# A change to a kernel

A Trainium2 kernel in raw Bass. Each change is traced through the code before it is run; then its result is given, and at the end why.

## The inputs

From the reference program:

~~~python
kernel_name = 'mk_xattn_ffn_d1_seqx_r4_1a51a3'
~~~

The reference program's inputs, by name, type and shape:

~~~text
x: float32 [4, 512, 512]
ctx_2048: float32 [4, 512, 512]
L0_xattn_Wh: float32 [4, 128, 128]
L0_xattn_wg_w: float32 [512, 512]
L0_xattn_wo_w: float32 [512, 512]
L0_xattn_gn_gamma: float32 [512]
L0_xattn_gn_beta: float32 [512]
L0_ffn_Wg: float32 [16, 512]
L0_ffn_W1: float32 [16, 352, 512]
L0_ffn_W3: float32 [16, 352, 512]
L0_ffn_W2: float32 [16, 512, 352]
L0_ffn_Ws1: float32 [704, 512]
L0_ffn_Ws3: float32 [704, 512]
L0_ffn_Ws2: float32 [512, 704]
~~~

## The kernel

This version passes the check below. Parts that the changes do not touch are left out, as marked.

~~~python
from contextlib import ExitStack
import concourse.bass as bass
from concourse import mybir
ALU = mybir.AluOpType
ACT = mybir.ActivationFunctionType
F32 = mybir.dt.float32
F32R = mybir.dt.float32r
BF16 = mybir.dt.bfloat16
I32 = mybir.dt.int32
U32 = mybir.dt.uint32
AX = mybir.AxisListType.X
P = 128
B, S, D = 4, 512, 512
H, HD = 4, 128
KT = D // P
ST = S // P
Q = 32
NQ = P // Q
TOK = B * S
NT = TOK // P
E, G, TOPG, TOPK = 16, 4, 2, 4
# ... lines 22 to 27 stand in the diff
GR = 4
NW = E + N_SHARED
W13 = KT * 2 * INTER
WCOL = W13 + IC * D
NR = TOK * TOPK // P + E
NRP = NR + 4
PIECE = WCOL // NT
WRUN = 8
LN_EPS, GN_EPS = 1e-5, 1e-3
SENTINEL = -9.0
# ... lines 38 to 68 left out
def stream(eng, phases, aheads, ring, ramp=2):
    most, least = max(aheads), min(aheads)
    starts = [sum(ph[0] for ph in phases[:i]) for i in range(len(phases) + 1)]
    def peeled(s):
        for i, ahead in enumerate(aheads):
            for p, (tiles, looped, fns, each_pass) in enumerate(phases):
                t = s + ahead - starts[p]
                if 0 <= t < tiles and fns[i]:
                    fns[i](t, t % ring, t // ring)
    at = -max(0, most)
    for p, (tiles, looped, fns, each_pass) in enumerate(phases):
        lo = starts[p] + min(max(0, ramp - least), tiles)
        hi = max(lo, starts[p] + tiles - max(0, most))
        hi = hi - (hi - lo) % ring if looped else lo
        while at < lo:
            peeled(at)
            at += 1
        if hi > lo:
            with eng.Fori(0, (hi - lo) // ring) as j:
                if each_pass:
                    each_pass(j)
                for u in range(ring):
                    for i, ahead in enumerate(aheads):
                        t = lo - starts[p] + u + ahead
                        if fns[i]:
                            fns[i](ring * j + t, t % ring, j + t // ring)
            at = hi
    while at < starts[-1] - min(0, least):
        peeled(at)
        at += 1
def xattn_moe(nc, x, heads, wg, wo, gn, wr, wexp, tables, qdecay, out):
    outer = ExitStack()
    with outer:
        def psum(name, shape, dt):
            return outer.enter_context(nc.psum_tensor(name, shape, dt))
        def sem(name):
            return outer.enter_context(nc.semaphore(name))
# ... lines 106 to 109 left out
        res = keep("res", [P, NT * D], F32)
# ... lines 111 to 116 left out
        with ExitStack() as front:
            wg_hi = front.enter_context(nc.sbuf_tensor("wg_hi", [P, KT, D], F32R))
            wg_lo = front.enter_context(nc.sbuf_tensor("wg_lo", [P, KT, D], F32R))
        with ExitStack() as early:
# ... lines 121 to 129 left out
            gate_out = sb1("gate_out", [P, 2, D], F32)
            w_sum, v_sum = gate_out[:, 0, :], gate_out[:, 1, :]
            wg_sb = sb1("wg_sb", [P, KT, D], F32)
            xq = sb1("xq", [P, XR, D], F32)
        with ExitStack() as late:
            late.enter_context(nc.sbuf_tensor("heads_keep", [P, KT * D + B * S + 2 * HCOL + AT_COL + HD + H * S + B + 2 * D], F32))
            wo_hi = late.enter_context(nc.sbuf_tensor("wo_hi", [P, KT, D], F32R))
            wo_lo = late.enter_context(nc.sbuf_tensor("wo_lo", [P, KT, D], F32R))
# ... lines 138 to 143 left out
        with ExitStack() as mid:
            def sb2(name, shape, dt):
                return mid.enter_context(nc.sbuf_tensor(name, shape, dt))
            o_sb = sb2("o_sb", [P, NT, D], F32)
            xin = sb2("xin", [P, 2, D], F32)
            gin = sb2("gin", [P, 2, D], F32)
            xr = sb2("xr", [P, 2, D], F32)
# ... lines 151 to 153 left out
            gn_sb = sb2("gn_sb", [P, 2, D], F32)
            wr_sb = sb2("wr_sb", [P, KT, E], F32)
            zero = sb2("zero", [P, D], F32)
# ... lines 157 to 162 left out
        def sb3(name, shape, dt):
            return keep(name, shape, dt)
        xg = sb3("xg", [P, XG, D], F32)
        xhi = sb3("xhi", [P, 2, KT * P], F32R)
        xlo = sb3("xlo", [P, 2, KT * P], F32R)
        sg = sb3("sg", [P, INTER], F32)
        hx = sb3("hx", [P, IC * P], F32)
        hhi = sb3("hhi", [P, IC * P], F32R)
        hlo = sb3("hlo", [P, IC * P], F32R)
        ysb = sb3("ysb", [P, 2, D], F32)
        scat = sb3("scat", [P, XR, D], F32)
        wo_sb = raw[:, 1, 0:KT * D].rearrange("p (k n) -> p k n", k=KT)
        gath = raw[:, :, :].rearrange("p a n -> p (a n)")[:, 0:GR * TOPK * D].rearrange("p (r k n) -> p r k n", r=GR, k=TOPK)
        rmax = sb3("rmax", [P, 2, NT], F32)
        score = sb3("score", [P, NT, E], F32)
        gsc = sb3("gsc", [P, NT, G], F32)
        gcmp = sb3("gcmp", [P, 2, NT, G * G], F32)
        gkeep = sb3("gkeep", [P, NT, G], F32)
        masked = sb3("masked", [P, NT, E], F32)
        top8 = sb3("top8", [P, NT, 8], F32)
        top8i = sb3("top8i", [P, NT, 8], U32)
        top8f = sb3("top8f", [P, NT, 8], F32)
        onehot = sb3("onehot", [P, NT, TOPK * E], F32)
        sel = sb3("sel", [P, NT * E], BF16)
        self32 = sb3("self32", [P, NT, E], F32)
        tcmp = sb3("tcmp", [P, E * E], F32)
        ntile = sb3("ntile", [P, 2, E], F32)
        slot = sb3("slot", [P, NT * E], F32)
        pick = sb3("pick", [P, NT, TOPK * E], F32)
        slotf = sb3("slotf", [P, NT * TOPK], F32)
        sloti = sb3("sloti", [P, NT * TOPK], I32)
        ecmp = sb3("ecmp", [1, NR, E], F32)
        tabf = sb3("tabf", [1, NRP + E], F32)
# ... lines 196 to 205 stand in the diff
        w1_loaded = [sem(f"w1_loaded{c}") for c in range(KT)]
        x_loaded = [sem(f"x_loaded{r}") for r in range(XR)]
        cbf_ready, zero_ready, zeroed = sem("cbf_ready"), sem("zero_ready"), sem("zeroed")
        s1_stats, s1_aggr, s1_std, s1_rstd, s1_xn = (sem(f"s1_{n}") for n in ("stats", "aggr", "std", "rstd", "xn"))
        s1_tr = sem("s1_tr")
        s1_xT, s1_xlo, s1_xnT = sem("s1_xT"), sem("s1_xlo"), sem("s1_xnT")
        wg_high, wg_low, warm = sem("wg_high"), sem("wg_low"), sem("warm")
        s1_mm = sem("s1_mm")
        s1_gate = sem("s1_gate")
# ... lines 215 to 227 left out
        b_tr, b_xT, r_mm, r_ready = (sem(n) for n in ("b_tr", "b_xT", "r_mm", "r_ready"))
        xn_stored = [sem(f"xn_stored{p}") for p in range(2)]
        rt, rt_exp, rt_sel, rt_mm, rt_slots, rt_done = (sem(n) for n in ("rt", "rt_exp", "rt_sel", "rt_mm", "rt_slots", "rt_done"))
        raw_loaded = [sem(f"raw_loaded{p}") for p in range(2)]
        first_hi, first_lo, w_hi = (sem(n) for n in ("first_hi", "first_lo", "w_hi"))
        w13_ready, w2_ready = sem("w13_ready"), sem("w2_ready")
        xg_loaded = [sem(f"xg_loaded{r}") for r in range(XG)]
        x_tr = sem("x_tr")
        x_hi, x_lo = sem("x_hi"), sem("x_lo")
# ... lines 237 to 242 stand in the diff
        scattered = [sem(f"scattered{r}") for r in range(XR)]
        gathered = [sem(f"gathered{r}") for r in range(GR)]
        comb = sem("comb")
        out_stored = [sem(f"out_stored{p}") for p in range(2)]
        block = outer.enter_context(nc.Block())
        def hold(eng, sem, value):
            if type(value) is not int:
                value = eng.snap(eng.to_reg(value))
            eng.wait_ge(c_loaded, 16)
            eng.wait_ge(sem, value)
        def rows(dram, t):
            return dram[bass.ds(t * P, P), :]
        @block.sync
        def _(sp):
            sp.dma_start(xq[:, 0, :], rows(x, 0)).then_inc(x_loaded[0], 16)
            sp.dma_start(const[:, :], tables).then_inc(c_loaded, 16)
            sp.dma_start(xq[:, 1, :], rows(x, 1)).then_inc(x_loaded[1], 16)
            for c in range(KT):
                sp.dma_start(wg_sb[:, c, :], wg[c * P:(c + 1) * P, :]).then_inc(w1_loaded[c], 16)
            def load_x(t, r, turn):
                if type(t) is int and t < 2:
                    return
                sp.wait_ge(s1_tr, t + 1)
                sp.dma_start(xq[:, r, :], rows(x, t)).then_inc(x_loaded[r], 16)
            def store_gate(t, r, turn):
                p = r % 2
                sp.wait_ge(s1_gate, 2 + t + 1)
                sp.dma_start(rows(gate_d, t), gate_out[:, p, :]).then_inc(gate_stored[p], 16)
            pipeline(sp, NT, [(3, load_x), (-2, store_gate)], ring=XR)
            sp.dma_start(wo_sb, wo.rearrange("(k p) n -> p k n", p=P)).then_inc(w3_loaded, 16)
            sp.dma_start(gn_sb[:, :, :], gn[None, :, :].to_broadcast([P, 2, D])).then_inc(w3_loaded, 16)
            sp.dma_start(wr_sb[:, :, :], wr.rearrange("(k p) n -> p k n", p=P)).then_inc(w3_loaded, 16)
            sp.wait_ge(zero_ready, 1)
            for c in range(NR // 8):
                sp.dma_start(xslot_d[c * 8 * P:(c + 1) * 8 * P, :].rearrange("(p r) n -> p r n", p=P),
                             zero[:, None, :].to_broadcast([P, 8, D])).then_inc(zeroed, 16)
            for p in range(2):
                sp.wait_ge(gate_stored[p], 16 * (NT // 2))
            def load_gate(t, r, turn):
                if type(t) is not int or t >= 2:
                    sp.wait_ge(a_tr, t - 1)
                sp.dma_start(gin[:, r % 2, :], rows(gate_d, r * ST + turn)).then_inc(gate_loaded[r % 2], 16)
            def load_x3(t, r, turn):
                if type(t) is not int or t >= 2:
                    sp.wait_ge(x1_ready, t - 1)
                sp.dma_start(xin[:, r % 2, :], rows(x, r * ST + turn)).then_inc(x3_loaded[r % 2], 16)
            def store_xn(t, r, turn):
                sp.wait_ge(xn_ready, t + 1)
                sp.dma_start(rows(xn_d, t), xr[:, r % 2, :]).then_inc(xn_stored[r % 2], 16)
            def load_tile(base, src):
                def fn(t, r, turn):
                    sp.wait_ge(x_tr, base + t + 1)
                    blocks = rows(src, t).rearrange("(c i) (q n) -> i q c n", i=Q, q=NQ)
                    for q in range(NQ):
                        sp.dma_start(xg[q * Q:(q + 1) * Q, r, :].rearrange("i (c n) -> i c n", c=NQ),
                                     blocks[:, q, :, :]).then_inc(xg_loaded[r], 16)
                return fn
            def first_tiles(t, p, half):
                if type(t) is int and t == NT - 2:
                    sp.wait_ge(gated, XG)
                    for r in range(XG):
                        sp.wait_ge(xn_stored[r % 2], 16 * (r // 2 + 1))
                        load_tile(0, xn_d)(r, r, 0)
            pipeline(sp, NT, [(2, load_gate), (-2, store_xn), (1, load_x3), (0, first_tiles)], ring=B)
            for p in range(2):
                sp.wait_ge(xn_stored[p], 16 * (NT // 2))
            sp.wait_ge(r_ready, NT)
# ... lines 310 to 319 stand in the diff
                sp.dma_start(rows(out, r * ST + turn), x1[:, t, :]).then_inc(out_stored[r % 2], 16)
            def load_scat(t, r, turn):
                if type(t) is not int or t >= XR:
                    sp.wait_ge(scattered[r], 16 * TOPK * turn)
                sp.dma_start(scat[:, r, :], rows(xn_d, t)).then_inc(scat_loaded[r], 16)
# ... lines 325 to 332 stand in the diff
        def _(pool):
            def load_head(h):
                pool.wait_ge(s_mm, ST * (h - 1))
                pool.dma_start(head_in[:, h % 2, :], heads[h, :, :]).then_inc(head_loaded[h % 2], 16)
            def load_quarter(h, q):
                cols = slice(HCOL // 4 * q, HCOL // 4 * (q + 1))
                pool.dma_start(head_in[:, h, cols], heads[h, :, cols]).then_inc(head_loaded[h], 16)
            pool.memset(zero[:, :], 0.0).then_inc(zero_ready, 1)
            pool.wait_ge(c_loaded, 16)
            pool.tensor_copy(cbf[:, :, :], const[:, C_UP:C_UP + 2 * P].rearrange("p (a n) -> p a n", a=2)).then_inc(cbf_ready, 1)
# ... lines 343 to 348 left out
            pool.dma_start(raw[:, 0, :].rearrange("p (a n) -> p a n", a=WRUN), wexp[0].rearrange("a p n -> p a n")).then_inc(raw_loaded[0], 16)
            def diagonals(h, p, half):
                for j in range(ST):
                    pool.wait_ge(at_max, ST * h + j + 1)
                    blk = at_sb[:, AT_OFF[j]:AT_OFF[j] + P]
                    pool.affine_select(out=blk, in_=blk, compare_op=ALU.is_ge, fill=0.0, base=0,
# ... lines 355 to 359 left out
            def split(o, p, half, before):
                up, down = slice(0, W13), slice(W13, WCOL)
                hold(pool, raw_loaded[p], 16 * (half + 1))
                hold(pool, mm1, 2 + before)
                pool.tensor_copy(whi[:, p, up], raw[:, p, up]).then_inc(w_hi, 1)
                hold(pool, w_hi, 2 * o - 3)
                pool.tensor_tensor(wlo[:, p, up], raw[:, p, up], whi[:, p, up].bitcast(F32), ALU.subtract).then_inc(w13_ready, 1)
                hold(pool, mm2, before)
                pool.tensor_copy(whi[:, p, down], raw[:, p, down]).then_inc(w_hi, 1)
                hold(pool, w_hi, 2 * o - 2)
                pool.tensor_tensor(wlo[:, p, down], raw[:, p, down], whi[:, p, down].bitcast(F32), ALU.subtract).then_inc(w2_ready, 1)
            def next_raw(o, p):
                hold(pool, w13_ready, o + 1)
                hold(pool, w2_ready, o + 1)
                pool.dma_start(raw[:, p, :].rearrange("p (a n) -> p a n", a=WRUN), wexp[bass.ds(o + 2, 1), :, :, :].rearrange("e a p n -> p (e a) n")).then_inc(raw_loaded[p], 16)
            def affine(t, p, half):
                hold(pool, o_normed, t + 1)
                pool.tensor_tensor(o_sb[:, bass.ds(t, 1), :], o_sb[:, bass.ds(t, 1), :], gn_sb[:, 0:1, :], ALU.mult).then_inc(o_gamma, 1)
                hold(pool, o_gamma, t + 1)
                pool.tensor_tensor(o_sb[:, bass.ds(t, 1), :], o_sb[:, bass.ds(t, 1), :], gn_sb[:, 1:2, :], ALU.add).then_inc(o_beta, 1)
            pool.wait_ge(wo_low, KT)
            pool.dma_start(raw[:, 1, :].rearrange("p (a n) -> p a n", a=WRUN), wexp[1].rearrange("a p n -> p a n")).then_inc(raw_loaded[1], 16)
# ... lines 382 to 389 stand in the diff
                    pool.wait_ge(scattered[(t - 2) % XR], 16 * TOPK * ((t - 2) // XR + 1))
                for k in range(TOPK):
                    pool.indirect_dma_start(
                        out=xslot_d, out_offset=bass.IndirectOffsetOnAxis(ap=sloti[:, t * TOPK + k:t * TOPK + k + 1], axis=0),
                        in_=scat[:, t % XR, :], in_offset=None).then_inc(scattered[t % XR], 16)
            pool.wait_ge(first_lo, 2 * NT)
            pool.dma_start(raw[:, 1, :].rearrange("p (a n) -> p a n", a=WRUN), wexp[3].rearrange("a p n -> p a n")).then_inc(raw_loaded[1], 16)
            pool.wait_ge(w13_ready, 2)
            pool.wait_ge(w2_ready, 2)
            pool.wait_ge(rt_done, 1)
            def tiles_through(o):
                return pool.value_load(order[0:1, bass.ds(o + NRP - 2, 1)], min_val=NT, max_val=NT + NR)
# ... lines 402 to 407 left out
            for p in range(2):
                pool.wait_ge(y_stored[p], 16 * (NR // 2))
            pool.wait_ge(w2_ready, NW)
            for t in range(NT):
                if t >= GR:
                    pool.wait_ge(comb, TOPK * (t - GR + 1))
                for k in range(TOPK):
                    pool.indirect_dma_start(
                        out=gath[:, t % GR, k, :], out_offset=None, in_=yslot_d,
                        in_offset=bass.IndirectOffsetOnAxis(ap=sloti[:, t * TOPK + k:t * TOPK + k + 1], axis=0)).then_inc(gathered[t % GR], 16)
        @block.scalar
        def _(act):
# ... lines 420 to 438 left out
            def relu_1(t, p, half):
                act.wait_ge(s1_mm, 2 + t + 1)
                if type(t) is not int or t >= 2:
                    act.wait_ge(gate_stored[p], 16 * half)
                act.activation(gate_out[:, p, :], ps[:, 2 + p, :], ACT.Relu).then_inc(s1_gate, 1)
            def wg_first(t, p, half):
                if type(t) is int and t == 0:
# ... lines 446 to 468 left out
            def norm_o(t):
                act.wait_ge(o_rstd, t // B + 1 if type(t) is int else ST)
# ... lines 471 to 480 left out
            def norm_ahead(t, p, half):
                if type(t) is not int or t >= B:
                    norm_o(t)
            act.wait_ge(raw_loaded[0], 16)
            def first_high(slot):
                def fn(t, p, half):
                    if slot and type(t) is int and t == 0:
# ... lines 488 to 490 left out
            def evac_a(t, p, half):
                act.wait_ge(a_tr, t + 1)
                if type(t) is not int or t >= 2:
                    act.wait_ge(a_mm, t - 1)
                act.activation(xT[:, p, :, :], ps[:, p, :], ACT.Copy).then_inc(a_xT, 1)
            def evac_b(t, p, half):
                act.wait_ge(b_tr, t + 1)
                if type(t) is not int or t >= 2:
# ... lines 499 to 506 left out
            def silu_g(base):
                def fn(t, p, half):
                    act.wait_ge(mm1, 2 + base + t + 1)
                    act.wait_ge(h_ready, base + t)
                    act.activation(sg[:, :], ps[:, 2, 0:INTER], ACT.Silu).then_inc(silu, 1)
                return fn
            def x_high(base):
                def fn(t, p, half):
                    act.wait_ge(x_tr, XG + base + t + 1)
                    act.wait_ge(mm1, base + t + 1)
                    act.activation(xhi[:, p, :], ps[:, p, :], ACT.Copy).then_inc(x_hi, 1)
                return fn
            def h_high(base):
                def fn(t, p, half):
                    act.wait_ge(h_tr, base + t + 1)
                    act.wait_ge(mm2, base + t)
                    act.activation(hhi[:, :], ps[:, 4, 0:IC * P], ACT.Copy).then_inc(h_hi, 1)
                return fn
            def y_evac(t, p, half):
                act.wait_ge(mm2, NT + t + 1)
                if type(t) is not int or t >= 2:
# ... lines 528 to 535 stand in the diff
            pe.sem_inc(s1_mm, 2)
            pe.sem_inc(mm1, 2)
            pe.wait_ge(c_loaded, 16)
            def transposes(dst, src, n, done):
                for k in range(n):
                    mm = pe.transpose(dst[:, k * P:(k + 1) * P], src[:, k * P:(k + 1) * P], ident)
                mm.then_inc(done, 1)
            def tr_1(t, r, turn):
                p = r % 2
                pe.wait_ge(s1_xn, t + 1)
                if type(t) is not int or t >= 2:
# ... lines 547 to 549 left out
            def gate_1(t, r, turn):
# ... lines 551 to 553 left out
                for k in range(KT):
                    if type(t) is int and t == 0:
# ... lines 556 to 615 left out
            def tr_a(t, p, half):
                pe.wait_ge(gated, t + 1)
                if type(t) is not int or t >= 2:
                    pe.wait_ge(a_lo, t - 1)
                transposes(ps[:, p, :], gin[:, p, :], KT, a_tr)
            def proj(t, p, half):
                pe.wait_ge(a_lo, t + 1)
                if type(t) is not int or t >= 2:
# ... lines 624 to 631 left out
            def tr_b(t, p, half):
                pe.wait_ge(xn_ready, t + 1)
                if type(t) is not int or t >= 2:
                    pe.wait_ge(b_xT, t - 1)
                transposes(ps[:, 4 + p, :], xr[:, p, :], KT, b_tr)
            def router(t, p, half):
                pe.wait_ge(b_xT, t + 1)
                if type(t) is not int or t >= 2:
# ... lines 640 to 646 left out
            def route(t, r, turn):
                if type(t) is not int or t != 1:
                    return
                pe.wait_ge(rt_sel, 1)
                pe.wait_ge(cbf_ready, 1)
                pe.matmul(ps[:, 7, 0:NT * E], cbf[:, 0, :], sel[:, :], start=True, stop=False, skip_group_check=True)
                for d in range(1, NT):
                    pe.matmul(ps[:, 7, d * E:NT * E], cbf[:, 1, :], sel[:, 0:(NT - d) * E], start=False, stop=(d == NT - 1), skip_group_check=True)
                for i in range(NT):
                    mm = pe.matmul(ps[:, 7, NT * E:(NT + 1) * E], cbf[:, 1, :], sel[:, i * E:(i + 1) * E], start=(i == 0), stop=(i == NT - 1))
                mm.then_inc(rt_mm, 1)
# ... lines 658 to 664 stand in the diff
                        pe.sem_inc(mm1, 1)
                        return
                    pe.wait_ge(w13_ready, need)
                    for m in range(2):
                        for k in range(KT):
                            c = (2 * k + m) * INTER
                            xh, xl = xhi[:, p, k * P:(k + 1) * P], xlo[:, p, k * P:(k + 1) * P]
                            wh, wl = whi[:, a, c:c + INTER], wlo[:, a, c:c + INTER]
                            pe.matmul(ps[:, 2 + m, 0:INTER], xh, wh, start=(k == 0), stop=False)
                            pe.matmul(ps[:, 2 + m, 0:INTER], xh, wl, start=False, stop=False)
                            mm = pe.matmul(ps[:, 2 + m, 0:INTER], xl, wh, start=False, stop=(k == KT - 1))
                    mm.then_inc(mm1, 1)
                return fn
            def down(base, which):
                def fn(t, r, turn):
                    p = r % 2
                    a, need = which(t, (r + 2) % XG)
                    pe.wait_ge(h_lo, base + t + 1)
                    if base == NT and type(t) is int and t == NR - 1:
                        pe.wait_ge(y_out, base + t + 1)
                        pe.sem_inc(mm2, 1)
                        return
                    pe.wait_ge(w2_ready, need)
                    pe.wait_ge(y_out, base + t + 1)
                    for k in range(IC):
                        c = W13 + k * D
                        hh, hl = hhi[:, k * P:(k + 1) * P], hlo[:, k * P:(k + 1) * P]
                        wh, wl = whi[:, a, c:c + D], wlo[:, a, c:c + D]
                        pe.matmul(ps[:, 5 + p, :], hh, wh, start=(k == 0), stop=False)
                        pe.matmul(ps[:, 5 + p, :], hh, wl, start=False, stop=False)
                        mm = pe.matmul(ps[:, 5 + p, :], hl, wh, start=False, stop=(k == IC - 1))
                    mm.then_inc(mm2, 1)
                return fn
            def tr_h(base):
                def fn(t, p, half):
                    pe.wait_ge(h_ready, base + t + 1)
                    pe.wait_ge(h_lo, base + t)
                    transposes(ps[:, 4, :], hx[:, :], IC, h_tr)
                return fn
            words = []
            def load_words(j):
                words[:] = [pe.value_load(packed[0:1, bass.ds(j + i, 1)], min_val=0, max_val=32 ** XG - 1) for i in range(2)]
            def routed(t, entry):
                if type(t) is int:
                    need = pe.value_load(order[0:1, t:t + 1], min_val=2, max_val=E + 1)
                else:
                    need = words[entry // XG] // 32 ** (entry % XG) % 32
                return bass.ds((need + 1) % 2, 1), need
            pe.wait_ge(h_pad, 1)
# ... lines 714 to 721 stand in the diff
                p = r % 2
                hold(dve, x_loaded[r], 16 * (turn + 1))
                dve.bn_stats(st1[:, p, :], xq[:, r, :]).then_inc(s1_stats, 1)
                hold(dve, s1_stats, t + 1)
                dve.bn_aggr(mv1[:, p, :], st1[:, p, :]).then_inc(s1_aggr, 1)
                dve.wait_ge(s1_std, t + 1)
                dve.reciprocal(sd1[:, p, 1:2], sd1[:, p, 0:1]).then_inc(s1_rstd, 1)
                dve.wait_ge(s1_rstd, t + 1)
                dve.tensor_scalar(xq[:, r, :], xq[:, r, :], mv1[:, p, 0:1], sd1[:, p, 1:2], ALU.subtract, ALU.mult).then_inc(s1_xn, 1)
            def low_1(t, r, turn):
                p = r % 2
                dve.wait_ge(s1_xT, t + 1)
                if type(t) is not int or t >= 2:
# ... lines 735 to 737 left out
            def wg_rest(t, r, turn):
                if type(t) is int and t == 0:
# ... lines 740 to 743 left out
            dve.sem_inc(x_tr, XG)
            dve.wait_ge(qdec_loaded, 16)
            def queries(h):
# ... lines 747 to 750 left out
                for b in range(B):
                    dve.wait_ge(q_mm, B * h + b + 1)
                    dve.tensor_tensor(q_sb[:, b:b + 1, :], ps[:, 2 + b % 2:3 + b % 2, :], qdec[:, h:h + 1, :], ALU.mult).then_inc(q_ready, 1)
            def context_sum(h):
# ... lines 755 to 761 left out
                for b in range(B):
                    dve.tensor_scalar(w_sum[:, b * HD:(b + 1) * HD], head_in[:, h % 2, HC_W:HC_W + HD], ctx_sum[:, b:b + 1], None,
                                      ALU.mult).then_inc(sum_w, 1)
# ... lines 765 to 787 left out
            def rstd_o(i):
# ... lines 789 to 792 left out
                dve.scalar_tensor_tensor(sd3[:, 2, mine], mv3[:, mine, 0], -1.0, sd3[:, 1, mine], ALU.mult, ALU.mult).then_inc(o_rstd, 1)
            def gate_o(t, p, half):
                dve.wait_ge(o_beta, t + 1)
                dve.wait_ge(gate_loaded[p], 16 * (half + 1))
                dve.tensor_tensor(gin[:, p:p + 1, :], gin[:, p:p + 1, :], o_sb[:, bass.ds(t, 1), :], ALU.mult).then_inc(gated, 1)
# ... lines 798 to 812 left out
            def gate_ahead(t, p, half):
                if type(t) is not int or t >= 1:
# ... lines 815 to 833 left out
            def norm_x2(t, p, half):
# ... lines 835 to 837 left out
                if type(t) is not int or t >= 2:
                    dve.wait_ge(b_tr, t - 1)
                    dve.wait_ge(xn_stored[p], 16 * half)
                dve.tensor_scalar(xr[:, p:p + 1, :], x1[:, bass.ds(t, 1), :], mv1[:, p, 0:1], sd1[:, p, 1:2],
                                  ALU.subtract, ALU.mult).then_inc(xn_ready, 1)
# ... lines 843 to 850 left out
            def step(ins):
                steps[0] += 1
                ins.then_inc(rt, 1)
                dve.wait_ge(rt, steps[0])
            dve.wait_ge(r_ready, NT)
            for p in range(2):
                dve.wait_ge(xn_stored[p], 16 * (NT // 2))
            dve.memset(hx[:, :], 0.0).then_inc(h_pad, 1)
            step(dve.tensor_reduce(rmax[:, 0, :], logits[:, :, :], AX, ALU.max))
            step(dve.tensor_tensor(score[:, :, :], logits[:, :, :], rmax[:, 0, :, None].to_broadcast([P, NT, E]), ALU.subtract))
# ... lines 861 to 867 stand in the diff
                def fn(t, r, turn):
                    p = r % 2
                    dve.wait_ge(xg_loaded[r], 16 * NQ * (base // XG + turn + 1))
                    if base or type(t) is not int or t >= 2:
                        dve.wait_ge(x_lo, base + t - 1)
                    dve.transpose(ps[:, p, :], xg[:, r, :].rearrange("p (c k j) -> p k c j", c=NQ, k=KT)).then_inc(x_tr, 1)
                return fn
            def x_low(base):
                def fn(t, r, turn):
                    p = r % 2
# ... lines 878 to 883 stand in the diff
                    dve.tensor_tensor(hlo[:, :], ps[:, 4, 0:IC * P], hhi[:, :].bitcast(F32), ALU.subtract).then_inc(h_lo, 1)
                return fn
            def add_shared(base):
              def fn(t, r, turn):
                p = r % 2
                dve.wait_ge(mm2, base + t + 1)
                dve.tensor_tensor(x1[:, bass.ds(t, 1), :], x1[:, bass.ds(t, 1), :], ps[:, 5 + p:6 + p, :], ALU.add).then_inc(y_out, 1)
              return fn
            mine = gsc[:, :, :, None].to_broadcast([P, NT, G, G])
            other = gsc[:, :, None, :].to_broadcast([P, NT, G, G])
# ... lines 894 to 897 left out
            def r_scores():
# ... lines 899 to 901 left out
                step(dve.tensor_tensor(score[:, :, :], score[:, :, :], rmax[:, 1, :, None].to_broadcast([P, NT, E]), ALU.mult))
# ... lines 903 to 905 left out
            def r_groups():
                step(dve.tensor_tensor(ties, ties, const[:, None, C_LG:C_LG + G * G].to_broadcast([P, NT, G * G]), ALU.mult))
                step(dve.tensor_tensor(beats, beats, ties, ALU.add))
                step(dve.tensor_reduce(gkeep[:, :, :], beats.rearrange("p t (g o) -> p (t g) o", g=G), AX, ALU.add))
                step(dve.tensor_scalar(gkeep[:, :, :], gkeep[:, :, :], TOPG - 0.5, -2.0, ALU.is_gt, ALU.mult))
# ... lines 911 to 913 left out
                for t in range(NT):
                    last = dve.max(top8[:, t, :], masked[:, t, :])
                step(last)
            def r_experts():
                for t in range(NT):
                    last = dve.max_index(top8i[:, t, :], top8[:, t, :], masked[:, t, :])
                step(last)
# ... lines 921 to 925 left out
            def r_places():
# ... lines 927 to 931 left out
                step(dve.tensor_tensor(tc, ntile[:, 0, None, :].to_broadcast([P, E, E]),
                                       const[:, C_LT:C_LT + E * E].rearrange("p (a b) -> p a b", a=E), ALU.mult))
                step(dve.tensor_reduce(ntile[:, 1, :], tc, AX, ALU.add))
                step(dve.scalar_tensor_tensor(slot[:, :].rearrange("p (t e) -> p t e", t=NT), ntile[:, 1, None, :].to_broadcast([P, NT, E]),
                                              float(P), ps[:, 7, 0:NT * E].rearrange("p (t e) -> p t e", t=NT), ALU.mult, ALU.add))
            def r_slots():
                step(dve.tensor_tensor(pick[:, :, :].rearrange("p t (k e) -> p t k e", k=TOPK), hot,
                                       slot[:, :].rearrange("p (t e) -> p t e", t=NT)[:, :, None, :].to_broadcast([P, NT, TOPK, E]), ALU.mult))
                step(dve.tensor_reduce(slotf[:, :], pick[:, :, :].rearrange("p t (k e) -> p (t k) e", k=TOPK), AX, ALU.add))
                dve.tensor_copy(sloti[:, :], slotf[:, :]).then_inc(rt_slots, 1)
            def r_tables():
                step(dve.tensor_tensor(ntile[0:1, 0, :], ntile[0:1, 0, :], ntile[0:1, 1, :], ALU.add))
                step(dve.tensor_tensor(ecmp[:, :, :], ntile[0:1, 0, None, :].to_broadcast([1, NR, E]),
                                       const[0:1, C_TILE:C_TILE + NR, None].to_broadcast([1, NR, E]), ALU.is_le))
                step(dve.tensor_reduce(tabf[:, 0:NR], ecmp[:, :, :], AX, ALU.add))
                step(dve.tensor_scalar(tabf[:, 0:NR], tabf[:, 0:NR], float(E - 1), 2.0, ALU.min, ALU.add))
                step(dve.tensor_scalar(tabf[:, NRP:NRP + E], ntile[0:1, 1, :], float(NT), None, ALU.add))
                step(dve.memset(tabf[:, NR:NRP], 0.0))
                step(dve.tensor_copy(order[:, :], tabf[:, :]))
                n = NR // XG
                entry = [tabf[:, i:i + XG * (n - 1) + 1:XG] for i in range(2, 2 + XG)]
                step(dve.scalar_tensor_tensor(packf[:, :], entry[3], 32.0, entry[2], ALU.mult, ALU.add))
                step(dve.scalar_tensor_tensor(packf[:, :], packf[:, :], 32.0, entry[1], ALU.mult, ALU.add))
                step(dve.scalar_tensor_tensor(packf[:, :], packf[:, :], 32.0, entry[0], ALU.mult, ALU.add))
                dve.tensor_copy(packed[:, :], packf[:, :]).then_inc(rt_done, 1)
            def route(t, r, turn):
                if type(t) is int and t < 4:
                    for part in ((r_scores, r_groups), (r_experts,), (r_places, r_slots), (r_tables,))[t]:
                        part()
            issued = {"comb": 0, "y_out": 2 + NT + NR}
            def add_last(t, r, turn):
                p = r % 2
                dve.wait_ge(mm2, NT + NR + t + 1)
# ... lines 965 to 968 left out
            def combine(quarter):
                def fn(s, r, turn):
                    begin, end = (max(0, min(TOPK * NT, ((4 * u + v) - 4 * LAG) * PACE // 4)) for u, v in ((s, quarter), (s, quarter + 1)))
                    for n in range(begin, end):
                        t, k = n // TOPK, n % TOPK
                        if k == 0:
                            dve.wait_ge(gathered[t % GR], 16 * TOPK * (t // GR + 1))
                        dve.wait_ge(y_out, issued["y_out"])
                        if n:
                            dve.wait_ge(comb, n)
                        dve.scalar_tensor_tensor(x1[:, t:t + 1, :], gath[:, t % GR, k:k + 1, :], top8[:, t:t + 1, k],
                                                 x1[:, t:t + 1, :], ALU.mult, ALU.add).then_inc(comb, 1)
                        issued["comb"] += 1
                return fn
            pipeline(dve, NT, [(2, x_turn(0)), (1, x_low(0)), (0, h_mult(0)), (-1, add_shared(0)), (0, h_low(0)), (0, first_low(1)), (1, route)], ring=XG)
# ... lines 984 to 992 stand in the diff
    r = np.arange(P)
    c[:, C_ID:C_ID + P] = np.eye(P)
    c[:, C_UP:C_UP + P] = r[:, None] < r[None, :]
    c[:, C_ONE:C_ONE + P] = 1.0
    e = np.arange(E)
    c[:, C_IOTA:C_IOTA + E] = e
    c[:, C_CAP:C_CAP + E] = P * e
    c[:, C_LT:C_LT + E * E] = (e[None, :] < e[:, None]).reshape(-1)
    g = np.arange(G)
    c[:, C_LG:C_LG + G * G] = (g[None, :] < g[:, None]).reshape(-1)
    c[:, C_TILE:C_TILE + NR] = np.arange(NR)
    c[:, C_EPS] = LN_EPS
    c[:, C_EPS + 1] = GN_EPS
    gam = 1.0 - 2.0 ** (-5.0 - np.arange(H, dtype=np.float64))
    query = gam[:, None] ** -np.arange(S, dtype=np.float64)[None, :]
    key = 1.0 / query / np.sqrt(np.cumsum(query, axis=1)) / np.sqrt(float(HD))
    c[:, C_KDEC:C_KDEC + H * ST] = key.reshape(H * ST, P).T
    return c, query.astype(np.float32)
def kernel(**inputs):
    import numpy as np
    import concourse.bacc as bacc
    from concourse.bass_utils import run_bass_kernel_spmd as run
    x = np.ascontiguousarray(inputs["x"]).reshape(TOK, D)
    ctxT = np.ascontiguousarray(inputs["ctx_2048"]).reshape(TOK, D).T.reshape(H, HD, TOK)
# ... lines 1017 to 1035 stand in the diff
              "gn_in": gn, "router_in": np.asarray(inputs["L0_ffn_Wg"]).T, "wexp_in": wexp,
              "tables_in": tables, "qdecay_in": qdecay}
    arrays = {n: np.ascontiguousarray(a) for n, a in arrays.items()}
    nc = bacc.Bacc("TRN2", target_bir_lowering=False, num_devices=1)
    aps = [nc.dram_tensor(n, a.shape, mybir.dt.from_np(a.dtype), kind="ExternalInput").ap() for n, a in arrays.items()]
    out = nc.dram_tensor("y_out", (B, S, D), F32, kind="ExternalOutput").ap()
    xattn_moe(nc, *aps, out.rearrange("b s d -> (b s) d"))
    r = run(nc, [arrays], core_ids=[0])
    return r.results[0]["y_out"]
~~~

## The check

Each version is built for the chip and then run in the instruction-level simulator with its race detector on. The run must end, and the outputs must be finite and agree with the reference within bounds. A version can fail by a data race, a semaphore race, a deadlock, NaN or inf, wrong values, a read of memory that it has not written, or a refusal by the build. The simulator fills memory that was never written with NaN and refuses most reads of bytes that still belong to an earlier tile.

## Change 1, to the kernel above

~~~diff
--- before.py
+++ after.py
@@ -22,6 +22,7 @@
 EG = E // G
 INTER = 352
 IC = 3
+HQ = IC * 32
 N_SHARED = 2
 XR = 4
 XG = 4
@@ -196,10 +197,13 @@
         order = sb3("order", [1, NRP + E], I32)
         packf = sb3("packf", [1, NR // XG], F32)
         packed = sb3("packed", [1, NR // XG], I32)
+        hz = sb3("hz", [P, 2, NQ * HQ], F32)
+        hq = sb3("hq", [P, 2, NQ * HQ], F32)
         ps = psum("ps", [P, 8, 512], F32)
         gate_d = nc.dram_tensor("gate_d", [TOK, D], F32, kind="Internal").ap()
         xn_d = nc.dram_tensor("xn_d", [TOK, D], F32, kind="Internal").ap()
         xslot_d = nc.dram_tensor("xslot_d", [NR * P, D], F32, kind="Internal").ap()
+        hrow_d = nc.dram_tensor("hrow_d", [2, NQ, P, HQ], F32, kind="Internal").ap()
         yslot_d = nc.dram_tensor("yslot_d", [NR * P, D], F32, kind="Internal").ap()
         qdec_loaded = sem("qdec_loaded")
         c_loaded, w3_loaded = sem("c_loaded"), sem("w3_loaded")
@@ -237,6 +241,8 @@
         mm1 = sem("mm1")
         silu, h_ready, h_tr, h_hi, h_lo, h_pad = (sem(n) for n in ("silu", "h_ready", "h_tr", "h_hi", "h_lo", "h_pad"))
         mm2 = sem("mm2")
+        hq_pad = sem("hq_pad")
+        h_put, h_got = ([sem(f"{n}{p}") for p in range(2)] for n in ("h_put", "h_got"))
         y_out = sem("y_out")
         y_stored = [sem(f"y_stored{p}") for p in range(2)]
         scat_loaded = [sem(f"scat_loaded{r}") for r in range(XR)]
@@ -310,10 +316,18 @@
             def next_tile(t, r, turn):
                 if type(t) is not int or t >= XG:
                     load_tile(0, xn_d)(t, r, turn)
+            def put_h(t, r, turn):
+                p = r % 2
+                sp.wait_ge(h_ready, NT + t + 1)
+                sp.dma_start(hrow_d[p].rearrange("q t n -> t q n"), hq[:, p, :].rearrange("t (q n) -> t q n", q=NQ)).then_inc(h_put[p], 16)
+            def get_h(t, r, turn):
+                p = r % 2
+                sp.wait_ge(h_put[p], 16 * (2 * turn + r // 2 + 1))
+                sp.dma_start(hz[:, p, :], hrow_d[p].rearrange("q (i c) n -> (q i) (c n)", c=NQ)).then_inc(h_got[p], 16)
             def store_y(t, r, turn):
                 p = r % 2
                 sp.wait_ge(y_out, 2 + NT + t + 1)
-                sp.dma_start(rows(yslot_d, t), ysb[:, p, :]).then_inc(y_stored[p], 16)
+                sp.dma_start(rows(yslot_d, t).rearrange("(i c) n -> c i n", c=NQ), ysb[:, p, :]).then_inc(y_stored[p], 16)
             def store_out(t, r, turn):
                 sp.wait_ge(y_out, 2 + NT + NR + t + 1)
                 sp.wait_ge(comb, TOPK * (t + 1))
@@ -325,8 +339,8 @@
             pipeline(sp, NT, [(XG, next_tile), (-2, load_scat)], ring=XG)
             for r in range(XR):
                 sp.wait_ge(scattered[r], 16 * TOPK * (NT // XR))
-            stream(sp, [(NR, True, (load_tile(NT, xslot_d), store_y, None), None),
-                        (NT, False, (load_tile(NT + NR, xn_d), None, store_out), None)], (XG, -1, -3), XG)
+            stream(sp, [(NR, True, (put_h, store_y, get_h, load_tile(NT, xslot_d), None), None),
+                        (NT, False, (None, None, None, load_tile(NT + NR, xn_d), store_out), None)], (0, -2, 0, XG, -4), XG)
             for p in range(2):
                 sp.wait_ge(out_stored[p], 16 * (NT // 2))
         @block.gpsimd
@@ -382,8 +396,9 @@
             pipeline(pool, NT, [(0, affine)], ramp=0)
             pool.wait_ge(first_lo, NT)
             pool.dma_start(raw[:, 0, :].rearrange("p (a n) -> p a n", a=WRUN), wexp[2].rearrange("a p n -> p a n")).then_inc(raw_loaded[0], 16)
+            pool.wait_ge(zeroed, 16 * (NR // 8))
+            pool.memset(hq[:, :, :], 0.0).then_inc(hq_pad, 1)
             pool.wait_ge(rt_slots, 1)
-            pool.wait_ge(zeroed, 16 * (NR // 8))
             for t in range(NT):
                 pool.wait_ge(scat_loaded[t % XR], 16 * (t // XR + 1))
                 if t >= 2:
@@ -528,8 +543,8 @@
                     act.wait_ge(y_stored[p], 16 * half)
                 act.activation(ysb[:, p, :], ps[:, 5 + p, :], ACT.Copy).then_inc(y_out, 1)
             pipeline(act, NT, [(1, x_high(0)), (0, silu_g(0)), (0, h_high(0)), (0, first_high(1))])
-            stream(act, [(NR, True, (x_high(NT), silu_g(NT), y_evac, h_high(NT)), None),
-                         (NT, True, (x_high(NT + NR), silu_g(NT + NR), None, h_high(NT + NR)), None)], (1, 0, -1, 0), 2)
+            stream(act, [(NR, True, (x_high(NT), silu_g(NT), h_high(NT), y_evac), None),
+                         (NT, True, (x_high(NT + NR), silu_g(NT + NR), h_high(NT + NR), None), None)], (1, 0, -1, -2), 2)
         @block.tensor
         def _(pe):
             pe.sem_inc(s1_tr, XR)
@@ -658,7 +673,7 @@
             def up(base, which):
                 def fn(t, r, turn):
                     p = r % 2
-                    a, need = which(t, 2 + r)
+                    a, need = which(t, XG - 1 + (r + 3) % XG)
                     pe.wait_ge(x_lo, base + t + 1)
                     pe.wait_ge(h_ready, base + t)
                     if base == NT and type(t) is int and t == NR - 1:
@@ -714,8 +729,8 @@
             first, last = (lambda t, place: (0, 1)), (lambda t, place: (1, NW))
             pipeline(pe, NT, [(0, route), (-1, down(0, first)), (0, tr_h(0)), (1, up(0, first))], ring=XG)
             pe.wait_ge(rt_done, 1)
-            stream(pe, [(NR, True, (down(NT, routed), tr_h(NT), up(NT, routed)), load_words),
-                        (NT, True, (down(NT + NR, last), tr_h(NT + NR), up(NT + NR, last)), None)], (-1, 0, 1), XG)
+            stream(pe, [(NR, True, (None, down(NT, routed), up(NT, routed)), load_words),
+                        (NT, True, (tr_h(NT + NR), down(NT + NR, last), up(NT + NR, last)), None)], (-1, -2, 1), XG)
         @block.vector
         def _(dve):
             def norm_1(t, r, turn):
@@ -861,7 +876,8 @@
             def h_mult(base):
                 def fn(t, p, half):
                     dve.wait_ge(silu, base + t + 1)
-                    dve.wait_ge(h_tr, base + t)
+                    if base == 0 or type(t) is not int or t:
+                        dve.wait_ge(h_tr, base + t)
                     dve.tensor_tensor(hx[:, 0:INTER], ps[:, 3, 0:INTER], sg[:, :], ALU.mult).then_inc(h_ready, 1)
                 return fn
             def x_turn(base):
@@ -878,6 +894,19 @@
                     dve.wait_ge(x_hi, base + t + 1)
                     dve.tensor_tensor(xlo[:, p, :], ps[:, p, :], xhi[:, p, :].bitcast(F32), ALU.subtract).then_inc(x_lo, 1)
                 return fn
+            def h_spread(t, r, turn):
+                p = r % 2
+                dve.wait_ge(silu, NT + t + 1)
+                if type(t) is not int or t >= 2:
+                    dve.wait_ge(h_put[p], 16 * (2 * turn + r // 2))
+                dve.tensor_tensor(hq[:, p, :].rearrange("p (q n) -> p q n", q=NQ)[:, :, 0:INTER // NQ],
+                                  ps[:, 3, 0:INTER].rearrange("p (q n) -> p q n", q=NQ),
+                                  sg[:, :].rearrange("p (q n) -> p q n", q=NQ), ALU.mult).then_inc(h_ready, 1)
+            def h_turn(t, r, turn):
+                p = r % 2
+                dve.wait_ge(h_got[p], 16 * (2 * turn + r // 2 + 1))
+                dve.wait_ge(h_lo, NT + t)
+                dve.transpose(ps[:, 4, 0:IC * P], hz[:, p, :].rearrange("p (c k j) -> p k c j", c=NQ, k=IC)).then_inc(h_tr, 1)
             def h_low(base):
                 def fn(t, p, half):
                     dve.wait_ge(h_hi, base + t + 1)
@@ -984,9 +1013,10 @@
             dve.wait_ge(first_lo, 2 * NT)
             dve.sem_inc(w13_ready, 1)
             dve.sem_inc(w2_ready, 1)
-            stream(dve, [(NR, True, (x_turn(NT), None, x_low(NT), None, h_mult(NT), None, None, h_low(NT), None), None),
-                         (NT, False, (x_turn(NT + NR), combine(0), x_low(NT + NR), combine(1), h_mult(NT + NR), add_last, combine(2),
-                                      h_low(NT + NR), combine(3)), None)], (2, 0, 1, 0, 0, -1, 0, 0, 0), XG)
+            dve.wait_ge(hq_pad, 1)
+            stream(dve, [(NR, True, (x_turn(NT), None, x_low(NT), None, h_spread, h_turn, None, None, h_low(NT), None), None),
+                         (NT, False, (x_turn(NT + NR), combine(0), x_low(NT + NR), combine(1), h_mult(NT + NR), None, add_last, combine(2),
+                                      h_low(NT + NR), combine(3)), None)], (2, 0, 1, 0, 0, -1, -2, 0, -1, 0), XG)
 def constants():
     import numpy as np
     c = np.zeros((P, C_ALL), np.float32)
@@ -1017,19 +1047,23 @@
     wh = np.ascontiguousarray(inputs["L0_xattn_Wh"])
     heads = np.concatenate([ctxT, wh, wh.transpose(0, 2, 1)], axis=2)
     gn = np.stack([inputs["L0_xattn_gn_gamma"], inputs["L0_xattn_gn_beta"]])
-    def pieces(w1, w3, w2):
+    def spread(w2):
+        quarter = np.zeros((NQ, HQ, D), w2.dtype)
+        quarter[:, :INTER // NQ] = w2.T.reshape(NQ, INTER // NQ, D)
+        return quarter.reshape(NQ, IC, Q, D).transpose(1, 0, 2, 3).reshape(IC * P, D)
+    def padded(w2):
+        return np.concatenate([w2.T, np.zeros((IC * P - INTER, D), w2.dtype)])
+    def pieces(w1, w3, down):
         def blocked(w):
             return w.T.reshape(NQ, KT, Q, INTER).transpose(1, 0, 2, 3).reshape(KT, P, INTER)
         up = np.stack([blocked(w1), blocked(w3)], axis=2)
-        down = np.zeros((IC * P, D), w2.dtype)
-        down[:INTER] = w2.T
         return np.concatenate([up.transpose(1, 0, 2, 3).reshape(P, W13),
                                down.reshape(IC, P, D).transpose(1, 0, 2).reshape(P, IC * D)], axis=1)
     w1, w3, w2 = (np.asarray(inputs[f"L0_ffn_W{n}"]) for n in (1, 3, 2))
     s1, s3, s2 = (np.asarray(inputs[f"L0_ffn_Ws{n}"]) for n in (1, 3, 2))
-    shared = [pieces(s1[i * INTER:(i + 1) * INTER], s3[i * INTER:(i + 1) * INTER], s2[:, i * INTER:(i + 1) * INTER])
+    shared = [pieces(s1[i * INTER:(i + 1) * INTER], s3[i * INTER:(i + 1) * INTER], padded(s2[:, i * INTER:(i + 1) * INTER]))
               for i in range(N_SHARED)]
-    wexp = np.stack([shared[0]] + [pieces(w1[e], w3[e], w2[e]) for e in range(E)] + [shared[1]])
+    wexp = np.stack([shared[0]] + [pieces(w1[e], w3[e], spread(w2[e])) for e in range(E)] + [shared[1]])
     wexp = wexp.reshape(NW, P, WRUN, WCOL // WRUN).transpose(0, 2, 1, 3)
     tables, qdecay = constants()
     arrays = {"x_in": x, "heads_in": heads, "wg_in": inputs["L0_xattn_wg_w"], "wo_in": inputs["L0_xattn_wo_w"],
~~~

### Trace

1. The hunks, in order.
- `HQ = IC * 32` = 96.
- `hz`, `hq` in SBUF, [P, 2, 384] F32 each. `hrow_d` in DRAM, [2, 4, 128, 96].
- Semaphores `hq_pad`, `h_put[2]`, `h_got[2]`.
- SP: `put_h`, `get_h`; `store_y` writes permuted rows; stream aheads (0, -2, 0, XG, -4).
- Pool: the `zeroed` wait moves up, followed by a memset of `hq`.
- ACT: `h_high` at -1, `y_evac` at -2.
- PE: routed `tr_h` removed, `down` at -2, `up` entry index changed.
- DVE: `h_spread`, `h_turn`; `h_mult` skips one wait; ten aheads.
- Host: `spread` for routed down-weights, `padded` for shared.

2. Layout of h. `h_spread` puts hidden q*88+n at `hq[tok, q*96+n]`, with 352/4 = 88. `put_h` stores it to `hrow_d[p][q, tok, n]`, both sides [128, 4, 96]. `get_h` views it as `(q i) (c n)`: q stride 12288 = 32*384, so q and i merge; c stride 96 merges with n. So `hz[32q+i, c*96+n]` is token 4i+c. `h_turn` reads blocks (k, c) and transposes 32x32 blocks, so bank 4 holds at partition 32q+j, column 128k+32c+i, hidden n = 32k+j of quarter q for token 4i+c. `spread` gives rows [k, q, j], the same order, with zeros for n of 88 to 95. Output partition 32c+i is token 4i+c, and `store_y` sends it to row 4i+c by `"(i c) n -> c i n"`. The values close.

3. Is `store_y` legal? Its DRAM side is [4, 32, 512], its SBUF side [128, 512]: 65536 elements each, in one order. The SBUF pattern as written steps partitions in dim 0 only, so the Trainium skill's warning about later dims stepping partitions is not met by this operand. That skill's DMA page chooses the engine count from each side's own slowest dim (here 4 and 128), and mentions two sides split differently. It does not say whether the builder insists on equal shapes, so a small refusal risk stays.

4. `h_turn` operands: F32 SBUF in, F32 PSUM out at bank 4, 384 columns, one bank. VectorE may write 4-byte dtypes to PSUM. `h_spread` has one PSUM input (`ps[:, 3, ...]`) and one SBUF input (`sg`), which the one-PSUM-input limit allows. Pool memsets only SBUF.

5. Semaphore counts. `get_h` waits `16 * (2 * turn + r // 2 + 1)`: t=0 gives 16, t=2 gives 32, t=5 (turn 1, r 1) gives 48 on `h_put[1]` after tiles 1, 3, 5. `h_spread` waits one less: t=2 gives 16, t=79 (turn 19, r 3) gives 624 = 39*16, tiles 1 to 77. So put(t) is never in flight beside put(t-2). get(t) follows `h_spread(t)`, which follows `h_turn(t-2)`, which waited on `h_got` for t-2. No shared count mixes two DMAs.

6. Buffer reuse. `hrow_d[p]` is rewritten by put(t) only after `h_ready` NT+t+1, hence after get(t-2) landed. `hz[p]` is rewritten after `h_turn(t-2)`; DVE's `h_low(t-2)` in between waits `h_hi`, which waits `h_tr`, so completion is real. Bank 4: `h_turn(t)` waits `h_lo` NT+t, after both readers of t-1. `hhi` is guarded by `mm2`, and `hlo` behind it through `h_hi`. The pad columns of `hq` come from Pool's memset, and DVE waits `hq_pad`; SP inherits that through `h_ready`.

7. Steady deadlock check at step s. PE: `down(s-2)`, `up(s+1)`. ACT: `x_high(s+1)`, `silu_g(s)`, `h_high(s-1)`, `y_evac(s-2)`. DVE: `x_turn(s+2)`, `x_low(s+1)`, `h_spread(s)`, `h_turn(s-1)`, `h_low(s-1)`. SP: put(s), `store_y(s-2)`, get(s), load(s+4). `h_turn(s-1)` needs get(s-1), SP's previous step, behind `y_evac(s-3)`, ACT's previous step. `h_high(s-1)` needs `down(s-2)`, first on PE in the step, whose `h_low(s-2)` is DVE's previous step. No cycle.

8. PE indices. least = -2 gives lo = 4. `up` takes tile 4j+5+u; `packed` begins at tile 4j+2, so entry 3+u. With r = (1+u)%4, `XG - 1 + (r + 3) % XG` = 3+u: correct, at most 6. `down` takes 4j+2+u, entry u: `(r + 2) % XG` agrees. hi = 79-3 = 76, 18 passes, last `packed` index 18 of 20.

9. Phase change. `h_mult(NT + NR)` at t=0 precedes `h_turn(79)` on DVE, so the skipped `h_tr` wait would have been circular. `hx` was last read by the last base-0 `tr_h`, and DVE already ran `h_low` behind it. For t=1 the wait is NT+NR+1, met by PE's `tr_h(0)`, which needs `h_lo` NT+NR from `h_low(79)` at the end of DVE step 80. Closed.

10. `combine` waits all of `y_out` 2+NT+NR and the gathers. `y_evac(79)` is now at ACT step 81 and needs DVE through step 80, so a combine at t=0 would hang while t=1 or later is safe. `LAG` is in lines left out; its name and subtraction fit a positive value, but it is not printed. `store_out` at -4 follows load(t+8), looser than the former -3 with load(t+7).

11. SBUF aliasing: stacks `late` and `mid` are closed before `sb3` allocates, so the new tensors may cover old ones. From the printed shapes `xg` to `packed` take 59456 bytes, so from `xg`'s start `hz` is about 59456 to 62528 and `hq` about 62528 to 65600. `heads_keep`, if HCOL = 2304 and AT_COL = 1280, is 52752 bytes, so from `late`'s base `wo_hi` ends at about 60944 and `wo_lo` at about 69136. The sum stays below `mid`'s end, so space does not grow there. But `hq` would lie on `mid`'s `zero` and tensors after it.

12. Can Pool's memset of `hq` meet an old use of those bytes? Pool waits `first_lo` NT and `zeroed`, not `rt_slots`. `first_lo` comes from DVE's mid pipeline. If the other uses of those bytes are known complete through `first_lo`, the memset is ordered; if not, it may be a data race. That pipeline's list is in lines left out (843 to 850), so this stays open. The `get_h` writes to `hz` come far later and are safe.

13. Weighing. Data layout, counts, indices, ring reuse and the step order all close on printed lines. What stays open is the early memset of `hq` over old bytes (a race if unordered), then `LAG`, then the shape pair of `store_y`. The riskiest new access is that memset; the printed lines that guard it are `pool.wait_ge(first_lo, NT)` and `pool.wait_ge(zeroed, 16 * (NR // 8))`. No printed line shows a fault, so the forecast is a pass, with a data race as the main alternative.

Verdict before the run: it passes the check (chance of passing: 59 in 100).

### Result

The version passed the check. It also gave the right result on a Trainium2 chip.

## Why change 1 passed

A near version deadlocked:

~~~text
DeadlockException: Deadlock detected!
simulate(): machine quiescent with 6 timeline(s) still parked — deadlock:
  Core 0: DVE waits for PE, PE waits for DVE.
  The program has branches, so an instruction said to be still to come may never run.
  Core 0: DVE is stuck at I-7366 (TensorTensor, kernel.py:880): h_tr (Sem202) is 95 and must be >= 96. PE I-5465 (Matmult, kernel.py:556) would add 1, but comes 28 instructions after I-5436, where PE is stuck; 12 more instructions would add to it.
[cut]
~~~

From that version to this one:

~~~diff
--- before.py
+++ after.py
@@ -877,5 +877,6 @@
                 def fn(t, p, half):
                     dve.wait_ge(silu, base + t + 1)
-                    dve.wait_ge(h_tr, base + t)
+                    if base == 0 or type(t) is not int or t:
+                        dve.wait_ge(h_tr, base + t)
                     dve.tensor_tensor(hx[:, 0:INTER], ps[:, 3, 0:INTER], sg[:, :], ALU.mult).then_inc(h_ready, 1)
                 return fn
~~~

The place that broke in the near version is the seam between routed and last shared tiles. With NT = 16 and NR = 80, `h_mult(NT + NR)` at t=0 has base 96. On DVE it has ahead 0 and stands before `h_turn` at -1, so at step 80 the first shared multiply precedes `h_turn(79)`. Before that step `h_tr` holds 16 + 79 = 95.

The near version kept `dve.wait_ge(h_tr, base + t)` unconditionally. Its message shows DVE stuck at I-7366 with `h_tr` at 95, needing 96. The message lists PE I-5465 as an adder and says 12 more would add. By the code, the missing 96th increment is DVE's own `h_turn(79)`, queued behind the wait; PE is likely held by what DVE has not yet produced.

`if base == 0 or type(t) is not int or t:` drops only that wait. It is safe because routed tiles use `hq`, not `hx`: the last earlier reader of `hx` is the last base-0 `tr_h`, whose `h_tr` ACT's `h_high` waited for before it raised `h_hi`, and the last base-0 `h_low`, which DVE has already run, waited for that `h_hi`. From t=1 the wait returns and guards `tr_h(0)`. The deciding rule, that an in-order queue cannot wait for its own later increment, rests here on the code's issue order and the message.

The trace in hindsight. Step 9 decided it: it found that the old wait "would have been circular" and named why `hx` is free without it. The near version's 95 against 96 confirms this.



The recount agrees on 624 = 39*16, 18 passes, entries 3 to 6, and 59456 bytes for the shapes `xg` to `packed`. Steps 10, 11 and 12 rested on left-out lines: `LAG`, the base address with HCOL and AT_COL, and the mid DVE pipeline. The pass settles that the `store_y` shapes build, that `combine` does not hang, and that the race detector found no unordered `hq` memset. Step 13 ranked that memset as riskiest; the only failure shown is at the seam.

To carry over. When a stage is moved to a later step in a two-phase software pipeline, list each engine's order at the phase seam and check whether a wait there needs an increment that the same engine issues later. Drop such a wait only if the buffer it guards is already free by another chain.
